# A change to a kernel

A Trainium2 kernel in raw Bass. Each change is traced through the code before it is run; then its result is given, and at the end why.

## The kernel

This version passes the check below.

~~~python
import concourse.bass as bass
from concourse import mybir
from contextlib import ExitStack
BATCH, FIELDS, DIM, CIN = 1024, 39, 16, 128
DENSE, HID1, HID2 = 16, 512, 256
P = 128
PAIR = 2
PAIRS = BATCH // (P * PAIR)
COLS = 512
CHUNK_B = COLS // DIM
TILE_CHUNKS = P // CHUNK_B
CHUNKS = PAIR * TILE_CHUNKS
PAIR_B = PAIR * P
BLOCKS = COLS // P
BLOCK_B = P // DIM
GW = FIELDS + 1
SPLIT = 3
SR = SPLIT * FIELDS
SHIFTS = [(0, 17, 12), (6, 5, 38), (7, 35, 28), (14, 22, 14), (10, 16, 28)]
PRODUCTS = [(0, 1), (0, 2), (1, 2), (0, 3), (1, 3), (1, 4), (2, 4)]
REPS, PRODS = len(SHIFTS), len(PRODUCTS)
KEPT = 3
USED_BY = [sum(s <= r for _, s in PRODUCTS) for r in range(REPS)]
HALVED = [0, 2, 3, 4, 6]
WHOLE = [i for i in range(PRODS) if i not in HALVED]
NH, NW = len(HALVED), len(WHOLE)
NEAR = [(15, 20), (29, 33), (2, 4), (5, 7)]
NEAR_FIELDS = [f for run in NEAR for f in range(*run)]
NEAR_ROWS = 125
TENSOR = {"usual": "C0 C1 R1+1 R2+1 T0-1 C2 C3 G0-1 R3+1 S0 G1-1 C4 R4+1 S1 C5 C6 G2-1 E0 R0+2 G3-1"}
SCALAR = {"usual": "K1+1 K2+1 V0-1 H0+1 G0-1 H2+1 S0 H3+1 G1-1 H4+1 S1 X0 H6+1 G2-1 K0+2 G3-1"}
VECTOR = {"usual": "P0+1 P1+1 P2+1 L0+1 P3+1 L2+1 P4+1 P5+1 L3+1 P6+1 L4+1 S0 L6+1 D0"}
CIN2_STEP = 1
TENSOR["cin2"] = "C0 C1 R1+1 R2+1 T0-1 C2 C3 R3+1 C4 R4+1 S0 G0-1 G1-1 C5 C6 G2-1 E0 R0+2 G3-1"
SCALAR["cin2"] = "K1+1 K2+1 V0-1 H0+1 H2+1 H3+1 H4+1 H6+1 S0 G0-1 G1-1 X0 G2-1 K0+2 G3-1"
LATE_STEP = TILE_CHUNKS - 1
TENSOR["before late"] = TENSOR["usual"].replace("R0+2 ", "")
SCALAR["before late"] = SCALAR["usual"].replace("K0+2 ", "")
VECTOR["before late"] = VECTOR["usual"].replace("S0 D0", "D0 S0")
TENSOR["late"] = "C0 C1 T0-1 C2 G0-1 G1-1 C3 S0 C4 C5 S1 R0+1 R1+1 G2-1 R2+1 E0 C6 G3-1 R3+1 R4+1 R0+2"
SCALAR["late"] = "V0-1 G0-1 G1-1 S0 S1 K0+1 K1+1 G2-1 K2+1 X0 H0+1 G3-1 H2+1 H3+1 H4+1 K0+2 H6+1"
def some(count):
    return not isinstance(count, int) or count > 0
def exists(k):
    return not isinstance(k, int) or 0 <= k < PAIRS * CHUNKS
def operations(orders, p, c):
    k, kind = p * CHUNKS + c, "usual"
    if some(p):
        kind = "cin2" if c == CIN2_STEP else kind
    else:
        kind = {LATE_STEP - 1: "before late", LATE_STEP: "late"}.get(c, kind)
    for word in orders.get(kind, orders["usual"]).split():
        offset = int(word[2:] or 0)
        if word[0] == "S" or exists(k + offset):
            yield word[0], int(word[1]), k + offset, c + offset
def rows(q):
    return bass.ds(q * PAIR_B, PAIR_B)
def shared_use(p, c, s):
    if c == CHUNKS - 2 or c == (2 if some(p) else LATE_STEP):
        tile = p * PAIR + c // TILE_CHUNKS + 1
        if not isinstance(tile, int) or tile < PAIR * PAIRS:
            return "prep", s, tile
    elif some(p):
        kind, blocks = {CIN2_STEP: ("cin2", [0]), 3: ("top1", [0, 1]), 4: ("top1", [2, 3]), 5: ("top2", [0, 1]),
                        7: ("top3", [0])}.get(c, ("none", []))
        if s < len(blocks):
            return kind, blocks[s], p - 1
    return "none", 0, p
TAIL_AT = {"cin2": 0, "top1": 1, "top2": 1 + HID1 // P, "top3": 1 + HID1 // P + HID2 // P}
PREP, TAIL = 2, 1 + HID1 // P + HID2 // P + 1
def build(nc, ids, ids_t, row_numbers, near_per_row, tables, sel, ident, block_mask, w0a, w0b, w1, dense_t, wt1, b1, wt2, b2, wt3, out):
    fp32, fp32r, bf16, i32 = mybir.dt.float32, mybir.dt.float32r, mybir.dt.bfloat16, mybir.dt.int32
    ALU, ACT = mybir.AluOpType, mybir.ActivationFunctionType
    M1, M2 = HID1 // P, HID2 // P
    ctx = ExitStack()
    with ctx:
        def sb(name, shape, dt=fp32):
            return ctx.enter_context(nc.sbuf_tensor(name, shape, dt))
        def pb(name, shape, dt=fp32):
            return ctx.enter_context(nc.psum_tensor(name, shape, dt))
        def sem(name):
            return ctx.enter_context(nc.semaphore(name))
        ids_all = sb("ids_all", [P, PAIR * PAIRS, FIELDS], i32)
        ids_tile = sb("ids_tile", [P, PAIR, FIELDS], i32)
        emb = sb("emb", [P, PAIR, FIELDS, DIM])
        parts = sb("parts", [P, DIM, SPLIT, FIELDS], bf16)
        parts_t = sb("parts_t", [SR, PAIR, P, DIM], bf16)
        kept = sb("kept", [SR, 2, KEPT, COLS])
        prod_hi = sb("prod_hi", [SR, 2, NH, COLS], fp32r)
        prod_lo = sb("prod_lo", [SR, 2, NH, COLS], fp32r)
        prod = sb("prod", [SR, 2, NW, COLS])
        x1 = sb("x1", [P, 2, COLS])
        x1_t = sb("x1_t", [P, 2, BLOCKS, CIN])
        emb_diag = sb("emb_diag", [P, 2, BLOCKS, BLOCK_B, GW])
        gram = sb("gram", [P, GW, PAIR_B])
        z12 = sb("z12", [P, 2, PAIR_B])
        room = gram[:, :, :].rearrange("p m b -> p (m b)")
        staging = room[0:SR, :]
        w0 = staging[:, 0:PRODS * CIN].rearrange("p (i o) -> p i o", o=CIN)
        w0_b = staging[:, PRODS * CIN:2 * PRODS * CIN].rearrange("p (i o) -> p i o", o=CIN)
        sel_f = staging[:, 2 * PRODS * CIN:2 * PRODS * CIN + REPS * SR].rearrange("p (r j) -> p r j", j=SR)
        near_room = room[0:NEAR_ROWS, 2 * PRODS * CIN + REPS * SR:]
        near_max, n_near = max(near_per_row), len(NEAR_FIELDS)
        sizes = [n_near * near_max * DIM, 2 * near_max * P, n_near * P]
        ends = [sum(sizes[:i]) for i in range(4)]
        near = near_room[:, ends[0]:ends[1]].rearrange("p (t j d) -> p t j d", t=n_near, d=DIM)
        one_hot = near_room[:, ends[1]:ends[2]].rearrange("p (a j b) -> p a j b", a=2, b=P)
        near_ids = near_room[:, ends[2]:ends[3]].rearrange("p (t b) -> p t b", b=P)
        near_ids_int = sb("near_ids_int", [NEAR_ROWS, n_near, P], i32)
        row_sb = sb("row_sb", [NEAR_ROWS, n_near, near_max])
        dense_sb = sb("dense_sb", [DENSE, BATCH])
        h1 = sb("h1", [P, M1, PAIR_B])
        h2 = sb("h2", [P, M2, PAIR_B])
        y_sb = sb("y_sb", [1, BATCH])
        sel_b = sb("sel_b", [SR, REPS, SR], bf16)
        id_f = sb("id_f", [P, P])
        id_b = sb("id_b", [P, P], bf16)
        mask = sb("mask", [P, BLOCK_B])
        w0_hi = sb("w0_hi", [SR, NH, CIN], fp32r)
        w0_lo = sb("w0_lo", [SR, NH, CIN], fp32r)
        w0_whole = sb("w0_whole", [SR, NW, CIN])
        w1_sb = sb("w1_sb", [P, FIELDS, CIN])
        wt1_z = sb("wt1_z", [P, 2, HID1])
        wt1_d = sb("wt1_d", [DENSE, HID1])
        b1_sb = sb("b1_sb", [P, M1])
        wt2_sb = sb("wt2_sb", [P, M1, HID2])
        b2_sb = sb("b2_sb", [P, M2])
        wt3_sb = sb("wt3_sb", [P, M2])
        rep_ps = [pb(f"rep_ps{i}", [P, COLS]) for i in range(2)]
        prod_ps = [pb(f"prod_ps{i}", [P, COLS]) for i in range(2)]
        x1_ps = pb("x1_ps", [P, COLS])
        x1_t_ps = pb("x1_t_ps", [P, BLOCKS, CIN])
        gram_ps = pb("gram_ps", [P, COLS])
        misc_ps = pb("misc_ps", [P, COLS])
        emb_t_ps = misc_ps[:, 0:BLOCKS * P].rearrange("p (q r) -> p q r", r=P)
        near_ps = prod_ps[1][:, 0:len(NEAR_FIELDS) * DIM].rearrange("p (t d) -> p t d", d=DIM)
        block_ps = [t[:, 0:BLOCK_B * GW] for t in (gram_ps, x1_t_ps[:, :, :].rearrange("p q o -> p (q o)"))]
        tail_ps = [misc_ps[:, 0:PAIR_B], gram_ps[:, 0:PAIR_B]]
        parts_ps = misc_ps[:, :].bitcast(bf16)\
            .rearrange("p (d b) -> p d b", b=P)
        HALF_D = DIM // PREP
        def is_last(q):
            return isinstance(q, int) and q == PAIRS - 1
        def tail_bank(kind, m, q):
            return tail_ps[(TAIL_AT[kind] + m) % 2 if is_last(q) else 0]
        ids_loaded, sel_loaded, id_loaded, mask_loaded = (sem(n) for n in (
            "ids_loaded", "sel_loaded", "id_loaded", "mask_loaded"))
        w0_loaded, w1_loaded, top_loaded = sem("w0_loaded"), sem("w1_loaded"), sem("top_loaded")
        y_stored = sem("y_stored")
        near_ids_loaded, near_loaded, row_loaded = sem("near_ids_loaded"), sem("near_loaded"), sem("row_loaded")
        near_ids_ready, one_hot_ready = sem("near_ids_ready"), sem("one_hot_ready")
        near_picked, near_copied = sem("near_picked"), sem("near_copied")
        gathered_first = sem("gathered_first")
        ids_copied = sem("ids_copied")
        gathering = sem("gathering")
        gathered = [sem(f"gathered{h}") for h in range(PAIR)]
        sel_ready, w0_ready = sem("sel_ready"), sem("w0_ready")
        diag_ones = sem("diag_ones")
        split_steps = sem("split_steps")
        parts_turned = sem("parts_turned")
        parts_t_ready = sem("parts_t_ready")
        rep_ready = sem("rep_ready")
        rep_copied = sem("rep_copied")
        prod_ready = sem("prod_ready")
        hi_ready, lo_ready = sem("hi_ready"), sem("lo_ready")
        x1_ready, x1_copied = sem("x1_ready"), sem("x1_copied")
        x1_turned, emb_turned = sem("x1_turned"), sem("emb_turned")
        x1_t_copied, diag_ready = sem("x1_t_copied"), sem("diag_ready")
        gram_ready, gram_copied = sem("gram_ready"), sem("gram_copied")
        tail_ready, tail_copied = sem("tail_ready"), sem("tail_copied")
        block = ctx.enter_context(nc.Block())
        @block.sync
        def _(sp):
            sp.dma_start(ids_all[:, :, :], ids.rearrange("(t p) f -> p t f", p=P)).then_inc(ids_loaded, 16)
            t = 0
            for f0, f1 in NEAR:
                sp.dma_start(near_ids_int[:, t:t + f1 - f0, :],
                             ids_t[None, f0:f1, 0:P].broadcast_to([NEAR_ROWS, f1 - f0, P])).then_inc(near_ids_loaded, 16)
                t += f1 - f0
            sp.dma_start(row_sb[:, :, :], row_numbers).then_inc(row_loaded, 16)
            for t, f in enumerate(NEAR_FIELDS):
                sp.dma_start(near[:, t, 0:near_per_row[t], :],
                             tables[f].rearrange("(p j) d -> p j d", p=NEAR_ROWS)).then_inc(near_loaded, 16)
            sp.dma_start(id_f[:, :], ident).then_inc(id_loaded, 16)
            sp.dma_start(sel_f[:, :, :], sel).then_inc(sel_loaded, 16)
            sp.dma_start(w0[:, :, :], w0a).then_inc(w0_loaded, 16)
            sp.dma_start(w0_b[:, :, :], w0b).then_inc(w0_loaded, 16)
            sp.dma_start(mask[:, :], block_mask).then_inc(mask_loaded, 16)
            sp.dma_start(w1_sb[:, :, :], w1.rearrange("(m n) o -> n m o", n=CIN)).then_inc(w1_loaded, 16)
            sp.dma_start(wt1_z[:, :, :],
                         wt1[0:2 * P, :].rearrange("(k p) n -> p k n", p=P)).then_inc(top_loaded, 16)
            sp.dma_start(wt1_d[:, :], wt1[2 * P:2 * P + DENSE, :]).then_inc(top_loaded, 16)
            sp.dma_start(wt2_sb[:, :, :], wt2.rearrange("(k p) n -> p k n", p=P)).then_inc(top_loaded, 16)
            sp.dma_start(b1_sb[:, :], b1).then_inc(top_loaded, 16)
            sp.dma_start(b2_sb[:, :], b2).then_inc(top_loaded, 16)
            sp.dma_start(wt3_sb[:, :], wt3).then_inc(top_loaded, 16)
            sp.dma_start(dense_sb[:, :], dense_t).then_inc(top_loaded, 16)
            sp.wait_ge(tail_copied, TAIL * PAIRS)
            sp.dma_start(out.rearrange("b a -> a b"), y_sb[:, :]).then_inc(y_stored, 16)
            sp.wait_ge(y_stored, 16)
        @block.gpsimd
        def _(pool):
            pool.wait_ge(ids_loaded, 16)
            def gather(p, h, first):
                if not first:
                    pool.wait_ge(split_steps, 4 * (p * PAIR - PAIR + h + 1))
                src = ids_all[:, h, :] if first else ids_all[:, bass.ds(p * PAIR + h, 1), :]\
                    .rearrange("p a f -> p (a f)")
                nc.gpsimd.tensor_copy(ids_tile[:, h, :], src).then_inc(ids_copied, 1)
                pool.wait_ge(ids_copied, p * PAIR + h + 1)
                pool.sem_inc(gathering, 1)
                for f in range(FIELDS):
                    if first and h == 0 and f in NEAR_FIELDS:
                        continue
                    pool.indirect_dma_start(emb[:, h, f, :], None, tables[f],
                                            bass.IndirectOffsetOnAxis(ap=ids_tile[:, h, f:f + 1], axis=0)
                                            ).then_inc(gathered_first if first and h == 0 else gathered[h], 16)
            for h in range(PAIR):
                gather(0, h, True)
            with pool.Fori(1, PAIRS) as p:
                for h in range(PAIR):
                    gather(p, h, False)
        @block.vector
        def _(dve):
            def split(tile, h):
                base = 4 * tile
                if some(tile):
                    dve.wait_ge(gathered[h], 16 * FIELDS // PAIR * (tile + h))
                else:
                    dve.wait_ge(near_copied, len(NEAR))
                    dve.wait_ge(gathered_first, 16 * (FIELDS - len(NEAR_FIELDS)))
                if some(tile):
                    dve.wait_ge(parts_turned, PREP * tile)
                e = emb[:, h, :, :].rearrange("p f d -> p d f")
                nc.vector.tensor_copy(parts[:, :, 0, :], e).then_inc(split_steps, 1)
                dve.wait_ge(split_steps, base + 1)
                nc.vector.tensor_tensor(e, e, parts[:, :, 0, :], ALU.subtract).then_inc(split_steps, 1)
                dve.wait_ge(split_steps, base + 2)
                nc.vector.tensor_copy(parts[:, :, 1, :], e).then_inc(split_steps, 1)
                dve.wait_ge(split_steps, base + 3)
                nc.vector.tensor_tensor(parts[:, :, 2, :], e, parts[:, :, 1, :], ALU.subtract
                                        ).then_inc(split_steps, 1)
            def multiply(k, c, i):
                a, r = PRODUCTS[i]
                if i == 0 or PRODUCTS[i - 1][1] != r:
                    dve.wait_ge(rep_ready, k * REPS + r + 1)
                    dve.wait_ge(rep_copied, k * KEPT + min(r + 1, KEPT))
                if i in HALVED:
                    n = HALVED.index(i)
                    if some(k * NH + n - 1):
                        dve.wait_ge(lo_ready, k * NH + n - 1)
                    dst = prod_ps[(c * NH + n) % 2][0:SR, :]
                else:
                    n = WHOLE.index(i)
                    if n == 0 and some(k - 1):
                        dve.wait_ge(x1_ready, k - 1)
                    dst = prod[:, c % 2, n, :]
                nc.vector.tensor_tensor(dst, kept[:, c % 2, a, :], rep_ps[(c * REPS + r) % 2][0:SR, :],
                                        ALU.mult).then_inc(prod_ready, 1)
            def low_part(k, c, i):
                n = HALVED.index(i)
                dve.wait_ge(hi_ready, k * NH + n + 1)
                nc.vector.tensor_tensor(prod_lo[:, c % 2, n, :], prod_ps[(c * NH + n) % 2][0:SR, :],
                                        prod_hi[:, c % 2, n, :].bitcast(fp32), ALU.subtract).then_inc(lo_ready, 1)
            def diagonal(k, c):
                dve.wait_ge(emb_turned, k + 1)
                if some(k - 1):
                    dve.wait_ge(gram_ready, (k - 1) * BLOCKS)
                e = emb_t_ps[:, :, None, 0:FIELDS].broadcast_to([P, BLOCKS, BLOCK_B, FIELDS])
                m = mask[:, None, :, None].broadcast_to([P, BLOCKS, BLOCK_B, FIELDS])
                nc.vector.tensor_tensor(emb_diag[:, c % 2, :, :, 0:FIELDS], e, m, ALU.mult).then_inc(diag_ready, 1)
            def step(p, c):
                for what, i, k_of, c_of in operations(VECTOR, p, c):
                    if what == "P":
                        multiply(k_of, c_of, i)
                    elif what == "L":
                        low_part(k_of, c_of, i)
                    elif what == "D":
                        diagonal(k_of, c_of)
                    elif shared_use(p, c + 1, 0)[0] == "prep":
                        split(shared_use(p, c + 1, 0)[2], ((c + 1) // TILE_CHUNKS + 1) % PAIR)
            dve.wait_ge(near_ids_loaded, 16 * len(NEAR))
            nc.vector.tensor_copy(near_ids, near_ids_int[:, :, :]).then_inc(near_ids_ready, 1)
            dve.wait_ge(near_ids_ready, 1)
            dve.wait_ge(row_loaded, 16)
            for t, n in enumerate(near_per_row):
                if t >= 2:
                    dve.wait_ge(near_picked, t - 1)
                nc.vector.tensor_tensor(one_hot[:, t % 2, 0:n, :],
                                        near_ids[:, t, None, :].broadcast_to([NEAR_ROWS, n, P]),
                                        row_sb[:, t, 0:n, None].broadcast_to([NEAR_ROWS, n, P]),
                                        ALU.is_equal).then_inc(one_hot_ready, 1)
            dve.wait_ge(mask_loaded, 16)
            for c in range(2):
                nc.vector.tensor_copy(emb_diag[:, c, :, :, FIELDS],
                                      mask[:, None, :].broadcast_to([P, BLOCKS, BLOCK_B])).then_inc(diag_ones, 1)
            dve.wait_ge(w0_loaded, 32)
            nc.vector.tensor_tensor(w0[:, :, :], w0[:, :, :], w0_b[:, :, :], ALU.add).then_inc(w0_ready, 1)
            dve.wait_ge(w0_ready, 1)
            for n, i in enumerate(HALVED):
                nc.vector.tensor_copy(w0_hi[:, n, :], w0[:, i, :]).then_inc(w0_ready, 1)
            for n, i in enumerate(WHOLE):
                nc.vector.tensor_copy(w0_whole[:, n, :], w0[:, i, :]).then_inc(w0_ready, 1)
            dve.wait_ge(w0_ready, 1 + PRODS)
            for n, i in enumerate(HALVED):
                nc.vector.tensor_tensor(w0_lo[:, n, :], w0[:, i, :], w0_hi[:, n, :].bitcast(fp32),
                                        ALU.subtract).then_inc(w0_ready, 1)
            split(0, 0)
            for c in range(-2, CHUNKS):
                step(0, c)
            with dve.Fori(1, PAIRS - 1) as p:
                for c in range(CHUNKS):
                    step(p, c)
            for c in range(CHUNKS):
                step(PAIRS - 1, c)
        @block.scalar
        def _(act):
            def copy_rep(k, c, r):
                act.wait_ge(rep_ready, k * REPS + r + 1)
                if r == 0 and some(k - 1):
                    act.wait_ge(prod_ready, (k - 1) * PRODS)
                    act.wait_ge(emb_turned, k - 1)
                nc.scalar.copy(kept[:, c % 2, r, :], rep_ps[(c * REPS + r) % 2][0:SR, :]).then_inc(rep_copied, 1)
            def high_part(k, c, i):
                n = HALVED.index(i)
                act.wait_ge(prod_ready, k * PRODS + i + 1)
                if n == 0 and some(k - 1):
                    act.wait_ge(x1_ready, k - 1)
                nc.scalar.copy(prod_hi[:, c % 2, n, :], prod_ps[(c * NH + n) % 2][0:SR, :]).then_inc(hi_ready, 1)
            def copy_x1(k, c):
                act.wait_ge(x1_ready, k + 1)
                if some(k - 1):
                    act.wait_ge(x1_turned, k - 1)
                nc.scalar.copy(x1[:, c % 2, :], x1_ps[:, :]).then_inc(x1_copied, 1)
            def copy_x1_t(k, c):
                act.wait_ge(x1_turned, k + 1)
                if some(k - 1):
                    act.wait_ge(gram_ready, (k - 1) * BLOCKS)
                nc.scalar.copy(x1_t[:, c % 2, :, :], x1_t_ps[:, :, :]).then_inc(x1_t_copied, 1)
            def copy_gram(k, c, q):
                act.wait_ge(gram_ready, k * BLOCKS + q + 1)
                b0 = (c % CHUNKS) * CHUNK_B + q * BLOCK_B
                nc.scalar.copy(gram[:, :, b0:b0 + BLOCK_B],
                               block_ps[q % 2].rearrange("p (b m) -> p m b", m=GW)).then_inc(gram_copied, 1)
            def prep(tile, h, g):
                act.wait_ge(parts_turned, tile * PREP + g + 1)
                nc.scalar.copy(parts_t[:, h, :, g * HALF_D:(g + 1) * HALF_D],
                               parts_ps[0:SR, :, :].rearrange("p d b -> p b d")).then_inc(parts_t_ready, 1)
            def cin2(q):
                act.wait_ge(tail_ready, q * TAIL + 1)
                nc.scalar.copy(z12[:, 0, :], gram[:, FIELDS, :])
                nc.scalar.copy(z12[:, 1, :], tail_bank("cin2", 0, q)).then_inc(tail_copied, 1)
                act.wait_ge(tail_copied, q * TAIL + 1)
            def relu(q, dst, bias, kind, m):
                act.wait_ge(tail_ready, q * TAIL + TAIL_AT[kind] + m + 1)
                nc.scalar.activation(dst[:, m, :], tail_bank(kind, m, q), ACT.Relu,
                                     bias=bias[:, m:m + 1]).then_inc(tail_copied, 1)
            def result(q):
                act.wait_ge(tail_ready, (q + 1) * TAIL)
                nc.scalar.copy(y_sb[0:1, rows(q)], tail_bank("top3", 0, q)[0:1, :]).then_inc(tail_copied, 1)
            def from_shared(kind, m, q, h):
                if kind == "prep":
                    prep(q, h, m)
                elif kind == "cin2":
                    cin2(q)
                elif kind == "top1":
                    relu(q, h1, b1_sb, kind, m)
                elif kind == "top2":
                    relu(q, h2, b2_sb, kind, m)
                elif kind == "top3":
                    result(q)
            def step(p, c):
                for what, i, k_of, c_of in operations(SCALAR, p, c):
                    if what == "K":
                        copy_rep(k_of, c_of, i)
                    elif what == "H":
                        high_part(k_of, c_of, i)
                    elif what == "X":
                        copy_x1(k_of, c_of)
                    elif what == "V":
                        copy_x1_t(k_of, c_of)
                    elif what == "G":
                        copy_gram(k_of, c_of, i)
                    elif what == "S":
                        from_shared(*shared_use(p, c, i), (c // TILE_CHUNKS + 1) % PAIR)
            act.wait_ge(sel_loaded, 16)
            nc.scalar.copy(sel_b[:, :, :], sel_f[:, :, :]).then_inc(sel_ready, 1)
            act.wait_ge(id_loaded, 16)
            nc.scalar.activation(id_b[:, :], id_f[:, :], ACT.Relu).then_inc(sel_ready, 1)
            act.wait_ge(top_loaded, 7 * 16)
            act.wait_ge(near_picked, len(NEAR_FIELDS))
            t = 0
            for f0, f1 in NEAR:
                nc.scalar.copy(emb[:, 0, f0:f1, :], near_ps[:, t:t + f1 - f0, :]).then_inc(near_copied, 1)
                t += f1 - f0
            for g in range(PREP):
                prep(0, 0, g)
            for c in range(-2, CHUNKS):
                step(0, c)
            with act.Fori(1, PAIRS - 1) as p:
                for c in range(CHUNKS):
                    step(p, c)
            for c in range(CHUNKS + 1):
                step(PAIRS - 1, c)
            cin2(PAIRS - 1)
            for m in range(M1):
                relu(PAIRS - 1, h1, b1_sb, "top1", m)
            for m in range(M2):
                relu(PAIRS - 1, h2, b2_sb, "top2", m)
            result(PAIRS - 1)
        @block.tensor
        def _(pe):
            def replicate(k, c, r):
                if r >= 2:
                    pe.wait_ge(rep_copied, k * KEPT + r - 1)
                    if r > 2:
                        pe.wait_ge(prod_ready, k * PRODS + USED_BY[r - 2])
                elif some(k):
                    pe.wait_ge(prod_ready, (k - 1) * PRODS + USED_BY[r + 3])
                b0 = (c % TILE_CHUNKS) * CHUNK_B
                rhs = parts_t[:, (c // TILE_CHUNKS) % PAIR, b0:b0 + CHUNK_B, :].rearrange("p b d -> p (b d)")
                nc.tensor.matmul(rep_ps[(c * REPS + r) % 2][0:SR, :], sel_b[:, r, :], rhs,
                                 start=True, stop=True).then_inc(rep_ready, 1)
            def cin1(k, c, i):
                if i == 0 and some(k):
                    pe.wait_ge(x1_copied, k)
                start, stop = i == 0, i == PRODS - 1
                if i in WHOLE:
                    n = WHOLE.index(i)
                    pe.wait_ge(prod_ready, k * PRODS + i + 1)
                    mm = nc.tensor.matmul(x1_ps[:, :], w0_whole[:, n, :], prod[:, c % 2, n, :], start=start, stop=stop)
                else:
                    n = HALVED.index(i)
                    pe.wait_ge(lo_ready, k * NH + n + 1)
                    hi, lo = prod_hi[:, c % 2, n, :], prod_lo[:, c % 2, n, :]
                    nc.tensor.matmul(x1_ps[:, :], w0_hi[:, n, :], hi, start=start, stop=False)
                    nc.tensor.matmul(x1_ps[:, :], w0_hi[:, n, :], lo, start=False, stop=False)
                    mm = nc.tensor.matmul(x1_ps[:, :], w0_lo[:, n, :], hi, start=False, stop=stop)
                if i == PRODS - 1:
                    mm.then_inc(x1_ready, 1)
            def turn_x1(k, c):
                pe.wait_ge(x1_copied, k + 1)
                if some(k):
                    pe.wait_ge(gram_copied, k * BLOCKS)
                for q in range(BLOCKS):
                    mm = nc.tensor.transpose(x1_t_ps[:, q, :], x1[:, c % 2, q * P:(q + 1) * P], id_f[:, :])
                mm.then_inc(x1_turned, 1)
            def turn_emb(k, c):
                pe.wait_ge(rep_copied, k * KEPT + 1)
                if some(k):
                    pe.wait_ge(diag_ready, k)
                for q in range(BLOCKS):
                    mm = nc.tensor.transpose(emb_t_ps[:, q, 0:SR], kept[:, c % 2, 0, q * P:(q + 1) * P],
                                             id_f[0:SR, 0:SR])
                mm.then_inc(emb_turned, 1)
            def gram_block(k, c, q):
                if q == 0:
                    pe.wait_ge(x1_t_copied, k + 1)
                    pe.wait_ge(diag_ready, k + 1)
                if q != 1 and some(k * BLOCKS + q - 1):
                    pe.wait_ge(gram_copied, k * BLOCKS + q - 1)
                nc.tensor.matmul(block_ps[q % 2], x1_t[:, c % 2, q, :],
                                 emb_diag[:, c % 2, q, :, :].rearrange("p b m -> p (b m)"),
                                 start=True, stop=True).then_inc(gram_ready, 1)
            def prep(tile, h, g):
                if g == 0:
                    pe.wait_ge(split_steps, 4 * (tile + 1))
                else:
                    pe.wait_ge(parts_t_ready, tile * PREP + g)
                for d in range(HALF_D):
                    mm = nc.tensor.transpose(parts_ps[0:SR, d, :],
                                             parts[:, g * HALF_D + d, :, :].rearrange("p s f -> p (s f)"), id_b[:, :])
                mm.then_inc(parts_turned, 1)
            def cin2(q):
                pe.wait_ge(gram_copied, (q + 1) * (CHUNKS * BLOCKS))
                for m in range(FIELDS):
                    mm = nc.tensor.matmul(tail_bank("cin2", 0, q), w1_sb[:, m, :], gram[:, m, :],
                                          start=(m == 0), stop=(m == FIELDS - 1))
                mm.then_inc(tail_ready, 1)
            def tail_start(q, kind, m):
                at = TAIL_AT[kind] + m
                pe.wait_ge(tail_copied, q * TAIL + (at - 1 if is_last(q) and at > 1 else at))
                return tail_bank(kind, m, q)
            def tail_input(q, kind, j):
                if is_last(q):
                    pe.wait_ge(tail_copied, q * TAIL + TAIL_AT[kind] + j + 1)
            def top1(q, m):
                o, cols = tail_start(q, "top1", m), slice(m * P, (m + 1) * P)
                nc.tensor.matmul(o, wt1_z[:, 0, cols], z12[:, 0, :], start=True, stop=False)
                nc.tensor.matmul(o, wt1_z[:, 1, cols], z12[:, 1, :], start=False, stop=False)
                nc.tensor.matmul(o, wt1_d[:, cols], dense_sb[:, rows(q)], start=False, stop=True).then_inc(tail_ready, 1)
            def top2(q, m):
                o = tail_start(q, "top2", m)
                for j in range(M1):
                    tail_input(q, "top1", j)
                    mm = nc.tensor.matmul(o, wt2_sb[:, j, m * P:(m + 1) * P], h1[:, j, :],
                                          start=(j == 0), stop=(j == M1 - 1))
                mm.then_inc(tail_ready, 1)
            def top3(q):
                o = tail_start(q, "top3", 0)
                for j in range(M2):
                    tail_input(q, "top2", j)
                    mm = nc.tensor.matmul(o[0:1, :], wt3_sb[:, j:j + 1], h2[:, j, :],
                                          start=(j == 0), stop=(j == M2 - 1))
                mm.then_inc(tail_ready, 1)
            def to_shared(kind, m, q, h):
                if kind == "prep":
                    prep(q, h, m)
                elif kind == "cin2":
                    cin2(q)
                elif kind == "top1":
                    top1(q, m)
                elif kind == "top2":
                    top2(q, m)
                elif kind == "top3":
                    top3(q)
            def wait_copied(kind, m, q, h):
                if kind == "prep":
                    pe.wait_ge(parts_t_ready, q * PREP + m + 1)
                elif kind != "none":
                    pe.wait_ge(tail_copied, q * TAIL + TAIL_AT[kind] + m + 1)
            def step(p, c):
                k, h = p * CHUNKS + c, (c // TILE_CHUNKS + 1) % PAIR
                for what, i, k_of, c_of in operations(TENSOR, p, c):
                    if what == "R":
                        if i == 0 and c_of % TILE_CHUNKS == 0:
                            pe.wait_ge(parts_t_ready, (p * PAIR + c_of // TILE_CHUNKS + 1) * PREP)
                        replicate(k_of, c_of, i)
                    elif what == "C":
                        cin1(k_of, c_of, i)
                    elif what == "T":
                        turn_x1(k_of, c_of)
                    elif what == "E":
                        for s in (0, 1):
                            wait_copied(*shared_use(p, c, s), h)
                        turn_emb(k_of, c_of)
                    elif what == "G":
                        gram_block(k_of, c_of, i)
                    elif what == "S" and shared_use(p, c, i)[0] != "none":
                        if i == 0:
                            pe.wait_ge(diag_ready, k)
                        to_shared(*shared_use(p, c, i), h)
            pe.wait_ge(near_loaded, 16 * len(NEAR_FIELDS))
            for t, n in enumerate(near_per_row):
                pe.wait_ge(one_hot_ready, t + 1)
                for j in range(n):
                    mm = nc.tensor.matmul(near_ps[:, t, :], one_hot[:, t % 2, j, :], near[:, t, j, :],
                                          start=(j == 0), stop=(j == n - 1))
                mm.then_inc(near_picked, 1)
            pe.wait_ge(sel_ready, 2)
            for g in range(PREP):
                prep(0, 0, g)
            pe.wait_ge(w0_ready, 1 + PRODS + NH)
            pe.wait_ge(diag_ones, 2)
            pe.wait_ge(w1_loaded, 16)
            pe.wait_ge(top_loaded, 7 * 16)
            for c in range(-2, CHUNKS):
                step(0, c)
            with pe.Fori(1, PAIRS - 1) as p:
                for c in range(CHUNKS):
                    step(p, c)
            for c in range(CHUNKS + 1):
                step(PAIRS - 1, c)
            cin2(PAIRS - 1)
            for m in range(M1):
                top1(PAIRS - 1, m)
            for m in range(M2):
                top2(PAIRS - 1, m)
            top3(PAIRS - 1)
def product_layout(np):
    none = FIELDS * FIELDS
    ab = np.full((SR, PRODS), none)
    ba = np.full((SR, PRODS), none)
    seen = set()
    for i, (r, s) in enumerate(PRODUCTS):
        for j in range(3):
            for m in range(FIELDS):
                a, b = (m + SHIFTS[r][j]) % FIELDS, (m + SHIFTS[s][j]) % FIELDS
                if (min(a, b), max(a, b)) in seen:
                    continue
                seen.add((min(a, b), max(a, b)))
                ab[j * FIELDS + m, i] = a * FIELDS + b
                if a != b:
                    ba[j * FIELDS + m, i] = b * FIELDS + a
    assert len(seen) == FIELDS * (FIELDS + 1) // 2
    return ab, ba
def kernel(**inputs):
    import numpy as np
    import concourse.bacc as bacc
    from concourse.bass_utils import run_bass_kernel_spmd
    nc = bacc.Bacc("TRN2", target_bir_lowering=False, num_devices=1)
    sel = np.zeros((SR, REPS, SR), np.float32)
    for r, shifts in enumerate(SHIFTS):
        for j in range(3):
            for m in range(FIELDS):
                for part in range(SPLIT):
                    sel[part * FIELDS + (m + shifts[j]) % FIELDS, r, j * FIELDS + m] = 1.0
    ident = np.eye(P, dtype=np.float32)
    block_mask = np.zeros((P, BLOCK_B), np.float32)
    for b in range(BLOCK_B):
        block_mask[b * DIM:(b + 1) * DIM, b] = 1.0
    w0 = np.concatenate([inputs["L0_rec_W0"], np.zeros((1, CIN), np.float32)])
    ab, ba = product_layout(np)
    near_per_row = [inputs[f"tbl_{f}"].shape[0] // NEAR_ROWS for f in NEAR_FIELDS]
    row_numbers = np.full((NEAR_ROWS, len(NEAR_FIELDS), max(near_per_row)), -1, np.float32)
    for t, n in enumerate(near_per_row):
        row_numbers[:, t, 0:n] = np.arange(NEAR_ROWS * n).reshape(NEAR_ROWS, n)
    arrays = {
        "ids": np.ascontiguousarray(inputs["ids"]), "ids_t": np.ascontiguousarray(inputs["ids"].T),
        "row_numbers": row_numbers,
        **{f"tbl_{f}": np.ascontiguousarray(inputs[f"tbl_{f}"]) for f in range(FIELDS)},
        "sel": sel, "ident": ident, "block_mask": block_mask,
        "w0a": w0[ab], "w0b": w0[ba],
        "w1": np.ascontiguousarray(inputs["L0_rec_W1"]),
        "dense_t": np.ascontiguousarray(inputs["dense_ctx"].T),
        "wt1": np.ascontiguousarray(inputs["W_top1"]),
        "b1": np.ascontiguousarray(inputs["b_top1"].reshape(-1, P).T),
        "wt2": np.ascontiguousarray(inputs["W_top2"]),
        "b2": np.ascontiguousarray(inputs["b_top2"].reshape(-1, P).T),
        "wt3": np.ascontiguousarray(inputs["W_top3"].reshape(-1, P).T),
    }
    ap = {n: nc.dram_tensor(n, a.shape, mybir.dt.from_np(a.dtype), kind="ExternalInput").ap()
          for n, a in arrays.items()}
    out = nc.dram_tensor("y", (BATCH, 1), mybir.dt.float32, kind="ExternalOutput").ap()
    build(nc, ap["ids"], ap["ids_t"], ap["row_numbers"], near_per_row, [ap[f"tbl_{f}"] for f in range(FIELDS)], ap["sel"], ap["ident"], ap["block_mask"],
          ap["w0a"], ap["w0b"], ap["w1"], ap["dense_t"], ap["wt1"], ap["b1"], ap["wt2"], ap["b2"], ap["wt3"], out)
    return run_bass_kernel_spmd(nc, [arrays], core_ids=[0]).results[0]["y"]
~~~

## The check

Each version is built for the chip and then run in the instruction-level simulator with its race detector on. The run must end, and the outputs must be finite and agree with the reference within bounds. A version can fail by a data race, a semaphore race, a deadlock, NaN or inf, wrong values, a read of memory that it has not written, or a refusal by the build. The simulator fills memory that was never written with NaN and refuses most reads of bytes that still belong to an earlier tile. The race detector takes semaphore waits and drains, with what follows from them, as order. Queue order serves between TensorE's matmuls and transposes, except in the row-tile case below; on another engine it does not order a compute instruction's write after an earlier compute instruction's read, whatever the distance. It also counts as data races, when nothing orders them, two engines on one PSUM bank and 32-partition quadrant, reads included; two matmuls from different row tiles of one tiling mode into one bank and quadrant; and two Pool instructions in which different Q7 cores both read or both write the same 16 partitions, the cores being counted from each operand's start partition. A wait on an engine's compute instruction covers its earlier compute instructions. Most reads of SBUF or PSUM bytes last written under another tensor's name are refused, padding included.

## Change 1, to the kernel above

~~~diff
--- before.py
+++ after.py
@@ -24,9 +24,13 @@
 HALVED = [0, 2, 3, 4, 6]
 WHOLE = [i for i in range(PRODS) if i not in HALVED]
 NH, NW = len(HALVED), len(WHOLE)
-NEAR = [(15, 20), (29, 33), (2, 4), (5, 7)]
+NEAR = [(15, 20), (2, 4), (29, 33), (5, 7)]
 NEAR_FIELDS = [f for run in NEAR for f in range(*run)]
+NEAR_RUNS = [(f0, f1, sum(b - a for a, b in NEAR[:r])) for r, (f0, f1) in enumerate(NEAR)]
+NEAR_HALF = 7
+assert all(t + f1 - f0 <= NEAR_HALF or t >= NEAR_HALF for f0, f1, t in NEAR_RUNS)
 NEAR_ROWS = 125
+ONE_HOTS = 6
 TENSOR = {"usual": "C0 C1 R1+1 R2+1 T0-1 C2 C3 G0-1 R3+1 S0 G1-1 C4 R4+1 S1 C5 C6 G2-1 E0 R0+2 G3-1"}
 SCALAR = {"usual": "K1+1 K2+1 V0-1 H0+1 G0-1 H2+1 S0 H3+1 G1-1 H4+1 S1 X0 H6+1 G2-1 K0+2 G3-1"}
 VECTOR = {"usual": "P0+1 P1+1 P2+1 L0+1 P3+1 L2+1 P4+1 P5+1 L3+1 P6+1 L4+1 S0 L6+1 D0"}
@@ -101,17 +105,18 @@
         sel_f = staging[:, 2 * PRODS * CIN:2 * PRODS * CIN + REPS * SR].rearrange("p (r j) -> p r j", j=SR)
         near_room = room[0:NEAR_ROWS, 2 * PRODS * CIN + REPS * SR:]
         near_max, n_near = max(near_per_row), len(NEAR_FIELDS)
-        sizes = [n_near * near_max * DIM, 2 * near_max * P, n_near * P]
+        sizes = [n_near * near_max * DIM, ONE_HOTS * near_max * P // 2, n_near * P]
         ends = [sum(sizes[:i]) for i in range(4)]
         near = near_room[:, ends[0]:ends[1]].rearrange("p (t j d) -> p t j d", t=n_near, d=DIM)
-        one_hot = near_room[:, ends[1]:ends[2]].rearrange("p (a j b) -> p a j b", a=2, b=P)
+        one_hot = near_room[:, ends[1]:ends[2]].bitcast(bf16).rearrange("p (a j b) -> p a j b", a=ONE_HOTS, b=P)
         near_ids = near_room[:, ends[2]:ends[3]].rearrange("p (t b) -> p t b", b=P)
+        near_parts = sb("near_parts", [NEAR_ROWS, n_near, near_max, SPLIT, DIM], bf16)
         near_ids_int = sb("near_ids_int", [NEAR_ROWS, n_near, P], i32)
         row_sb = sb("row_sb", [NEAR_ROWS, n_near, near_max])
         dense_sb = sb("dense_sb", [DENSE, BATCH])
         h1 = sb("h1", [P, M1, PAIR_B])
         h2 = sb("h2", [P, M2, PAIR_B])
-        y_sb = sb("y_sb", [1, BATCH])
+        y_sb = dense_sb[0:1, :]
         sel_b = sb("sel_b", [SR, REPS, SR], bf16)
         id_f = sb("id_f", [P, P])
         id_b = sb("id_b", [P, P], bf16)
@@ -133,7 +138,10 @@
         gram_ps = pb("gram_ps", [P, COLS])
         misc_ps = pb("misc_ps", [P, COLS])
         emb_t_ps = misc_ps[:, 0:BLOCKS * P].rearrange("p (q r) -> p q r", r=P)
-        near_ps = prod_ps[1][:, 0:len(NEAR_FIELDS) * DIM].rearrange("p (t d) -> p t d", d=DIM)
+        near_ps = [prod_ps[a][:, 0:NEAR_HALF * SPLIT * DIM].rearrange("p (t s d) -> p t s d", s=SPLIT, d=DIM)
+                   for a in range(2)]
+        def near_run(f0, f1, t, part):
+            return near_ps[t // NEAR_HALF][:, t % NEAR_HALF:t % NEAR_HALF + f1 - f0, part, :]
         block_ps = [t[:, 0:BLOCK_B * GW] for t in (gram_ps, x1_t_ps[:, :, :].rearrange("p q o -> p (q o)"))]
         tail_ps = [misc_ps[:, 0:PAIR_B], gram_ps[:, 0:PAIR_B]]
         parts_ps = misc_ps[:, :].bitcast(bf16)\
@@ -149,7 +157,10 @@
         y_stored = sem("y_stored")
         near_ids_loaded, near_loaded, row_loaded = sem("near_ids_loaded"), sem("near_loaded"), sem("row_loaded")
         near_ids_ready, one_hot_ready = sem("near_ids_ready"), sem("one_hot_ready")
-        near_picked, near_copied = sem("near_picked"), sem("near_copied")
+        near_filled = sem("near_filled")
+        near_split = sem("near_split")
+        near_picked = sem("near_picked")
+        near_first, near_added = sem("near_first"), sem("near_added")
         gathered_first = sem("gathered_first")
         ids_copied = sem("ids_copied")
         gathering = sem("gathering")
@@ -172,11 +183,9 @@
         @block.sync
         def _(sp):
             sp.dma_start(ids_all[:, :, :], ids.rearrange("(t p) f -> p t f", p=P)).then_inc(ids_loaded, 16)
-            t = 0
-            for f0, f1 in NEAR:
+            for f0, f1, t in NEAR_RUNS:
                 sp.dma_start(near_ids_int[:, t:t + f1 - f0, :],
                              ids_t[None, f0:f1, 0:P].broadcast_to([NEAR_ROWS, f1 - f0, P])).then_inc(near_ids_loaded, 16)
-                t += f1 - f0
             sp.dma_start(row_sb[:, :, :], row_numbers).then_inc(row_loaded, 16)
             for t, f in enumerate(NEAR_FIELDS):
                 sp.dma_start(near[:, t, 0:near_per_row[t], :],
@@ -196,7 +205,7 @@
             sp.dma_start(wt3_sb[:, :], wt3).then_inc(top_loaded, 16)
             sp.dma_start(dense_sb[:, :], dense_t).then_inc(top_loaded, 16)
             sp.wait_ge(tail_copied, TAIL * PAIRS)
-            sp.dma_start(out.rearrange("b a -> a b"), y_sb[:, :]).then_inc(y_stored, 16)
+            sp.dma_start(out.rearrange("b a -> a b"), y_sb).then_inc(y_stored, 16)
             sp.wait_ge(y_stored, 16)
         @block.gpsimd
         def _(pool):
@@ -227,7 +236,7 @@
                 if some(tile):
                     dve.wait_ge(gathered[h], 16 * FIELDS // PAIR * (tile + h))
                 else:
-                    dve.wait_ge(near_copied, len(NEAR))
+                    dve.wait_ge(near_added, 2 * len(NEAR))
                     dve.wait_ge(gathered_first, 16 * (FIELDS - len(NEAR_FIELDS)))
                 if some(tile):
                     dve.wait_ge(parts_turned, PREP * tile)
@@ -279,14 +288,24 @@
                         diagonal(k_of, c_of)
                     elif shared_use(p, c + 1, 0)[0] == "prep":
                         split(shared_use(p, c + 1, 0)[2], ((c + 1) // TILE_CHUNKS + 1) % PAIR)
+            for t, n in enumerate(near_per_row):
+                if n < near_max:
+                    nc.vector.memset(near[:, t, n:, :], 0.0).then_inc(near_filled, 1)
             dve.wait_ge(near_ids_loaded, 16 * len(NEAR))
             nc.vector.tensor_copy(near_ids, near_ids_int[:, :, :]).then_inc(near_ids_ready, 1)
             dve.wait_ge(near_ids_ready, 1)
             dve.wait_ge(row_loaded, 16)
             for t, n in enumerate(near_per_row):
-                if t >= 2:
-                    dve.wait_ge(near_picked, t - 1)
-                nc.vector.tensor_tensor(one_hot[:, t % 2, 0:n, :],
+                if t >= ONE_HOTS:
+                    dve.wait_ge(near_picked, t - ONE_HOTS + 1)
+                if t == ONE_HOTS - 1:
+                    dve.wait_ge(near_split, 1)
+                    nc.vector.tensor_tensor(near, near, near_parts[:, :, :, 0, :], ALU.subtract).then_inc(near_split, 1)
+                if t == ONE_HOTS:
+                    dve.wait_ge(near_split, 3)
+                    nc.vector.tensor_tensor(near_parts[:, :, :, 2, :], near, near_parts[:, :, :, 1, :],
+                                            ALU.subtract).then_inc(near_split, 1)
+                nc.vector.tensor_tensor(one_hot[:, t % ONE_HOTS, 0:n, :],
                                         near_ids[:, t, None, :].broadcast_to([NEAR_ROWS, n, P]),
                                         row_sb[:, t, 0:n, None].broadcast_to([NEAR_ROWS, n, P]),
                                         ALU.is_equal).then_inc(one_hot_ready, 1)
@@ -305,6 +324,13 @@
             for n, i in enumerate(HALVED):
                 nc.vector.tensor_tensor(w0_lo[:, n, :], w0[:, i, :], w0_hi[:, n, :].bitcast(fp32),
                                         ALU.subtract).then_inc(w0_ready, 1)
+            dve.wait_ge(near_first, len(NEAR))
+            for part in (1, 2):
+                for r, (f0, f1, t) in enumerate(NEAR_RUNS):
+                    if part == 2:
+                        dve.wait_ge(near_added, r + 1)
+                    e = emb[:, 0, f0:f1, :]
+                    nc.vector.tensor_tensor(e, near_run(f0, f1, t, part), e, ALU.add).then_inc(near_added, 1)
             split(0, 0)
             for c in range(-2, CHUNKS):
                 step(0, c)
@@ -357,7 +383,7 @@
                                      bias=bias[:, m:m + 1]).then_inc(tail_copied, 1)
             def result(q):
                 act.wait_ge(tail_ready, (q + 1) * TAIL)
-                nc.scalar.copy(y_sb[0:1, rows(q)], tail_bank("top3", 0, q)[0:1, :]).then_inc(tail_copied, 1)
+                nc.scalar.copy(y_sb[:, rows(q)], tail_bank("top3", 0, q)[0:1, :]).then_inc(tail_copied, 1)
             def from_shared(kind, m, q, h):
                 if kind == "prep":
                     prep(q, h, m)
@@ -383,16 +409,19 @@
                         copy_gram(k_of, c_of, i)
                     elif what == "S":
                         from_shared(*shared_use(p, c, i), (c // TILE_CHUNKS + 1) % PAIR)
+            act.wait_ge(near_loaded, 16 * n_near)
+            act.wait_ge(near_filled, sum(n < near_max for n in near_per_row))
+            nc.scalar.copy(near_parts[:, :, :, 0, :], near).then_inc(near_split, 1)
+            act.wait_ge(near_split, 2)
+            nc.scalar.copy(near_parts[:, :, :, 1, :], near).then_inc(near_split, 1)
             act.wait_ge(sel_loaded, 16)
             nc.scalar.copy(sel_b[:, :, :], sel_f[:, :, :]).then_inc(sel_ready, 1)
             act.wait_ge(id_loaded, 16)
             nc.scalar.activation(id_b[:, :], id_f[:, :], ACT.Relu).then_inc(sel_ready, 1)
             act.wait_ge(top_loaded, 7 * 16)
-            act.wait_ge(near_picked, len(NEAR_FIELDS))
-            t = 0
-            for f0, f1 in NEAR:
-                nc.scalar.copy(emb[:, 0, f0:f1, :], near_ps[:, t:t + f1 - f0, :]).then_inc(near_copied, 1)
-                t += f1 - f0
+            act.wait_ge(near_picked, n_near)
+            for f0, f1, t in NEAR_RUNS:
+                nc.scalar.copy(emb[:, 0, f0:f1, :], near_run(f0, f1, t, 0)).then_inc(near_first, 1)
             for g in range(PREP):
                 prep(0, 0, g)
             for c in range(-2, CHUNKS):
@@ -540,12 +569,12 @@
                         if i == 0:
                             pe.wait_ge(diag_ready, k)
                         to_shared(*shared_use(p, c, i), h)
-            pe.wait_ge(near_loaded, 16 * len(NEAR_FIELDS))
+            pe.wait_ge(near_split, 4)
             for t, n in enumerate(near_per_row):
                 pe.wait_ge(one_hot_ready, t + 1)
                 for j in range(n):
-                    mm = nc.tensor.matmul(near_ps[:, t, :], one_hot[:, t % 2, j, :], near[:, t, j, :],
-                                          start=(j == 0), stop=(j == n - 1))
+                    mm = nc.tensor.matmul(near_ps[t // NEAR_HALF][:, t % NEAR_HALF, :, :], one_hot[:, t % ONE_HOTS, j, :],
+                                          near_parts[:, t, j, :, :], start=(j == 0), stop=(j == n - 1))
                 mm.then_inc(near_picked, 1)
             pe.wait_ge(sel_ready, 2)
             for g in range(PREP):
~~~

### Trace

**Step 1. Hunks in order.**
- Constants: `NEAR` reordered; `NEAR_RUNS`, `NEAR_HALF = 7` with an assert; `ONE_HOTS = 6`.
- Buffers: the `one_hot` region grows and becomes bf16 with 6 slots; new SBUF tensor `near_parts`; `y_sb` becomes a view of `dense_sb` row 0.
- PSUM: `near_ps` becomes two views, in `prod_ps[0]` and `prod_ps[1]`; helper `near_run`.
- Semaphores: `near_copied` goes; `near_filled`, `near_split`, `near_first`, `near_added` come.
- sync: the loop over runs and the `y_sb` store operand.
- DVE: `split(0, 0)` waits on `near_added`; memsets of `near`; the one-hot loop with two subtractions inside; eight adds into `emb`.
- ACT: `result` writes the new `y_sb`; two copies into `near_parts`; the `emb` copies read part 0.
- PE: first wait becomes `near_split` 4; the matmuls take `near_parts` and 6 slots.

**Step 2. Runs and the assert.** The runs have 5, 2, 4 and 2 fields, so `n_near` = 13. The starts t are 0, 5, 7, 11. The first two end at 5 and 7, both at most 7; the others start at 7 or later. The assert holds. Each half holds at most 7 fields.

**Step 3. PSUM shape.** One half takes 7 * 3 * 16 = 336 fp32 columns, under the 512 of a bank. One matmul writes 48 columns from a moving operand `near_parts[:, t, j, :, :]` of 3 * 16 = 48. Both operands are bf16 over 125 partitions, and the output has 128 partitions. Groups in one bank run one after another, each closed before the next `start`, so a cleared written bit harms no open sum.

**Step 4. Room inside `gram`.** `room` has 40 * 256 = 10240 fp32 per partition. The staging part takes 1792 + 585 = 2377, leaving 7863. With m = `near_max`, the old need is 208m + 256m + 1664, the new one 208m + 384m + 1664 = 592m + 1664. That fits for m up to 10. The table sizes are not printed, so m cannot be fixed here; the old form allowed m up to 13. This remains a small open risk of an earlier refusal.

**Step 5. SBUF total.** Does `near_parts` overflow? It adds 13 * m * 3 * 16 * 2 = 1248m bytes, while the old `y_sb` gives back 4096. Adding the other tensors:
- `ids_all` to `parts_t`: 1248 + 312 + 4992 + 3744 + 8192 = 18488.
- `kept`, `prod_hi`, `prod_lo`, `prod`: 61440, running 79928.
- `x1`, `x1_t`, `emb_diag`, `gram`, `z12`: 61440, running 141368.
- `near_ids_int` 6656, `dense_sb` 4096, `h1` 4096, `h2` 2048: running 158264.
- `sel_b`, `id_f`, `id_b`, `mask`: 1970, running 160234.
- `w0_*` 6144, `w1_sb` 19968, `wt1_*` 6144, `wt2_sb` 4096, the small ones 32: running 196618.

With `row_sb` the rest is 1300m. At m = 10 the sum is 209618 bytes, against about 212992 usable (208 KiB, as the Trainium skill's SBUF page gives it). Alignment padding over 34 tensors is small next to about 3,200. It fits wherever step 4 fits.

**Step 6. Filling `near`.** Are the unwritten rows j >= n read by the whole-tile copy? The memset `near[:, t, n:, :]` writes them, and ACT waits `near_filled` at the number of short tables and `near_loaded` 16 * 13. The DMA writes `0:n`, disjoint from the memset. Every byte is written under the same tensor before `nc.scalar.copy(near_parts[:, :, :, 0, :], near)`.

**Step 7. The `near_split` chain alone.** ACT's first copy raises it to 1. DVE at t = 5 waits 1, subtracts in place, raises it to 2. ACT waits 2, copies part 1, raises it to 3. DVE waits 3, writes part 2, raises it to 4. Each increment follows a wait on the one before, so no wait can be met by a different increment. The values are consistent; what stands around them on DVE and PE is the next question.

**Step 8. The one-hot loop by hand.**
- t = 0 to 4: neither wait applies; slots 0 to 4 are written and `one_hot_ready` reaches 5.
- t = 5: `if t == ONE_HOTS - 1` applies. `near_split` 1 arrives from ACT, the subtraction gives 2, slot 5 is written, `one_hot_ready` = 6.
- t = 6: first `if t >= ONE_HOTS: dve.wait_ge(near_picked, t - ONE_HOTS + 1)`, a wait for `near_picked` >= 1. Only below it stands `if t == ONE_HOTS:` with the wait for 3 and the subtraction that raises `near_split` to 4.

Who raises `near_picked`? Only PE's `mm.then_inc(near_picked, 1)`, inside the loop after `pe.wait_ge(near_split, 4)`.

**Step 9. Following the cycle.** PE stands at its first near instruction with `near_split` >= 4 required. ACT gives 1 and 3, DVE gives 2 at t = 5, so the value rests at 3. The fourth increment is the DVE instruction behind the `near_picked` wait. That wait needs PE's first group, which needs the fourth increment. Is there some other source? `near_split` has exactly four increments in the code: two on ACT, two on DVE, each issued once. `near_picked` has no other source either. Could DVE skip past the wait? It sits in DVE's own instruction stream, so everything written after it stays behind it. With 13 fields, t = 6 is always reached. The cycle closes on every schedule.

**Step 10. Who else stops.** ACT goes on through `sel_b` and `id_b`, then stands at `near_picked` >= 13. SP stands at `tail_copied` >= TAIL * PAIRS. Pool does the pair 0 gathers for both halves and then waits on `split_steps`. None of them can release DVE or PE.

**Step 11. Slot reuse.** Slot 0 at t = 6 is protected by `near_picked` 1 and slot 0 at t = 12 by `near_picked` 7. The reuse waits have the right counts; only the position of the first one relative to the subtraction matters.

**Step 12. The later adds.** DVE waits `near_first` 4 before reading `emb` and the PSUM banks, so ACT's reads of `prod_ps` have ended. Each add has one PSUM input and one SBUF input, which is legal. Part 2 waits `near_added` r + 1, the part 1 add of the same run; `split` waits 8. This is sound, though never reached.

**Step 13. `y_sb` over `dense_sb`.** `result(q)` writes columns `rows(q)` of partition 0. `top1(q)` reads those columns earlier, and the ACT wait on `tail_ready` (q + 1) * TAIL covers those matmuls. Later q read other columns. The load of `dense_sb` is covered by ACT's `top_loaded` wait at 7 * 16.

**Step 14. Before the stop, a race?** DVE's in-place subtraction on `near` follows ACT's read through `near_split` 1; ACT's second read follows it through 2. The one-hot writes at t = 0 to 5 go to six different slots next to `near`, not over it. No access before the stop lacks an order.

**Step 15. Weighing.** The certain fault is the cycle of step 9: DVE at t = 6 waits for PE's first pick, PE waits for the part 2 subtraction that DVE has placed after that wait. The only competitor that could come earlier is a refusal if `near_max` exceeds 10, which the printed lines do not show. The forecast is a deadlock.

Verdict before the run: it deadlocks (chance of passing: 2 in 100).

### Result

The version deadlocked.

~~~text
DeadlockException: Deadlock detected!
simulate(): machine quiescent with 17 timeline(s) still parked — deadlock:
  core 0 I-1737: parked on SemWait { wait: SyncWait { sync_type: semaphore, id: 115, ant_name: Some("near_picked"), wait_mode: sem_ge_imm, wait_value: Some(13), wait_reg: None }, receive_overhead_ns: 8 }
  core 0 I-2921: parked on SemWait { wait: SyncWait { sync_type: semaphore, id: 114, ant_name: Some("near_split"), wait_mode: sem_ge_imm, wait_value: Some(4), wait_reg: None }, receive_overhead_ns: 12 }
  core 0 I-5261: parked on SemWait { wait: SyncWait { sync_type: semaphore, id: 126, ant_name: Some("split_steps"), wait_mode: sem_ge_reg, wait_value: None, wait_reg: Some("Pool_tmp_300") }, receive_overhead_ns: 8 }
[cut]
~~~

## Trying a fix

Step 9 found this. I-2921, parked on near_split >= 4, is PE's wait before its first near matmul. I-1737, parked on near_picked >= 13, is ACT's, starved behind it. DVE's fourth near_split increment stands after its wait for near_picked 1, so it has to come first.

~~~diff
--- before.py
+++ after.py
@@ -297,6 +297,4 @@
             dve.wait_ge(row_loaded, 16)
             for t, n in enumerate(near_per_row):
-                if t >= ONE_HOTS:
-                    dve.wait_ge(near_picked, t - ONE_HOTS + 1)
                 if t == ONE_HOTS - 1:
                     dve.wait_ge(near_split, 1)
@@ -306,4 +304,6 @@
                     nc.vector.tensor_tensor(near_parts[:, :, :, 2, :], near, near_parts[:, :, :, 1, :],
                                             ALU.subtract).then_inc(near_split, 1)
+                if t >= ONE_HOTS:
+                    dve.wait_ge(near_picked, t - ONE_HOTS + 1)
                 nc.vector.tensor_tensor(one_hot[:, t % ONE_HOTS, 0:n, :],
                                         near_ids[:, t, None, :].broadcast_to([NEAR_ROWS, n, P]),
~~~

At t = 6 DVE now waits only for near_split 3, which ACT supplies without PE, and raises it to 4. PE then picks group 0 from slot 0, and near_picked 1 frees that slot before it is rewritten. The moved subtraction touches no one_hot slot, and no count or size changes. The remaining risk is a fault hidden behind the stop, in the eight adds or in y_sb over dense_sb; both trace as ordered, so a pass is likely. Chance of passing: 92 in 100.

The patched version passed the check.

The run confirms that the near phase ends and that the eight adds and the shared `y_sb` row pass the check; it says nothing of a chip, where the patched version was not run. The patch cures the fault. It only moves the slot-reuse wait behind the two subtractions, adds no order, and gives up no part of the change and no slot protection.

## Why change 1 failed

The deciding rule comes from the code: each engine takes its waits in written order, and a semaphore with no other source cannot be raised from behind a wait that depends on it. Before the change, PE's first wait was for `near_loaded`, and nothing that its first group needed stood behind a `near_picked` wait. A chip would hang as well (not run), since the Trainium skill's page on debugging hangs names unsatisfiable semaphore waits as a cause.

The trace in hindsight. Steps 8 and 9 decided it, and they hold. The message bears out PE's wait, and step 10's account of ACT at 13 and Pool at `split_steps`. Its printed lines do not show DVE's wait for `near_picked` 1; the pass after only that wait was moved bears it out. Step 4 rested on table sizes that are not printed; its doubt about a refusal is settled, since the version was built and simulated, so `near_max` is at most 10 by its own 592m + 1664 against 7863. The access, slot and space claims of steps 5, 6 and 11 to 13 agree with the pass of the patched version, which keeps those accesses, counts and sizes.

To carry over. When work that another engine waits for is slotted into a producer loop with a slot-reuse wait, check in which trip that wait first applies, and whether the engine that satisfies it needs the slotted work before the step which that wait counts.
